# Moving the gated residual update that closes each feed-forward block from VectorE to GpSimd, with its semaphore waits and link counts

A Trainium2 kernel in raw Bass, reviewed for correctness before it was run.

## The reference

~~~python
import numpy as np
import jax
import jax.numpy as jnp
def _softmax(x, axis=-1):
    return jax.nn.softmax(x, axis=axis)
def _gelu(x):
    return jax.nn.gelu(x, approximate=True)
def _silu(x):
    return jax.nn.silu(x)
def _sigmoid(x):
    return jax.nn.sigmoid(x)
def _layernorm(x, axis=-1, eps=1e-05):
    m = jnp.mean(x, axis=axis, keepdims=True)
    v = jnp.var(x, axis=axis, keepdims=True)
    return (x - m) / jnp.sqrt(v + eps)
def _scatter_add(tgt, idx, src, axis=0):
    return tgt.at[idx].add(src)
def _segment_sum(src, seg, n):
    return jax.ops.segment_sum(src, seg, n)
kernel_name = 'mk_flamingo_gated_d2_seqx_r8_bc422d'
def setup_inputs(seed: int=0):
    np.random.seed(seed)
    _w = jnp.asarray
    def _rec_inputs():
        import jax
        import jax.numpy as jnp
        _rk = jax.random.key(seed)
        x = 7.22e-05 + 1 * jax.random.normal(jax.random.fold_in(_rk, 1), (16, 56, 128), jnp.float32)
        _lenS = 56 - jax.random.randint(jax.random.fold_in(_rk, 7), (16,), 0, max(1, 56 // 4) + 1, jnp.int32)
        _lenS2 = 1500 - jax.random.randint(jax.random.fold_in(_rk, 8), (16,), 0, max(1, 1500 // 4) + 1, jnp.int32)
        _ctx_1024P = jax.random.normal(jax.random.fold_in(_rk, 11), (16, 16, 128), jnp.float32)
        _ctx_1024c = jax.random.dirichlet(jax.random.fold_in(_rk, 511), 0.3 * jnp.ones((16,), jnp.float32), (16, 1500))
        _ctx_1024t = jnp.einsum('bsk,bkd->bsd', _ctx_1024c, _ctx_1024P)
        _ctx_1024t = _ctx_1024t * jax.lax.rsqrt(jnp.mean(jnp.square(_ctx_1024t)) + 1e-12) * 0.953939
        ctx_1024 = 4.13588e-05 + 0.999923 * (_ctx_1024t + 0.3 * jax.random.normal(jax.random.fold_in(_rk, 611), (16, 1500, 128), jnp.float32))
        _validS = jnp.arange(56)[None, :] < _lenS[:, None]
        _validS2 = jnp.arange(1500)[None, :] < _lenS2[:, None]
        _causal = jnp.tril(jnp.ones((56, 56), dtype=bool))
        mask_BxSxS2_ik1 = jnp.where(jnp.broadcast_to(_validS2[:, None, :], (16, 56, 1500)), 1, 0).astype(jnp.int32)
        _g = jax.random.normal(jax.random.fold_in(_rk, 9001), (2, 2), jnp.float32)
        _g = jnp.sign(_g) * jnp.maximum(jnp.abs(_g), 1.0) + (_g == 0) * 1.0
        g_xattn = _g[0]
        g_ffn = _g[1]
        return (x, ctx_1024, mask_BxSxS2_ik1, g_xattn, g_ffn)
    x, ctx_1024, mask_BxSxS2_ik1, g_xattn, g_ffn = _rec_inputs()
    def _L0_xattn_setup():
        import jax, jax.numpy as jnp
        import numpy as np
        D_MODEL = 128
        NUM_HEADS = 16
        HEAD_DIM = D_MODEL // NUM_HEADS
        B, S = (4, 256)
        key = jax.random.key(seed)
        ks = jax.random.split(key, 11)
        scale = 1.0 / np.sqrt(D_MODEL)
        return {'query': jax.random.normal(ks[0], (B, S, D_MODEL), jnp.float32), 'key': jax.random.normal(ks[1], (B, S, D_MODEL), jnp.float32), 'value': jax.random.normal(ks[2], (B, S, D_MODEL), jnp.float32), 'Wq': jax.random.normal(ks[3], (D_MODEL, D_MODEL), jnp.float32) * scale, 'bq': jnp.zeros((D_MODEL,), jnp.float32), 'Wk': jax.random.normal(ks[4], (D_MODEL, D_MODEL), jnp.float32) * scale, 'bk': jnp.zeros((D_MODEL,), jnp.float32), 'Wv': jax.random.normal(ks[5], (D_MODEL, D_MODEL), jnp.float32) * scale, 'bv': jnp.zeros((D_MODEL,), jnp.float32), 'Wo': jax.random.normal(ks[6], (D_MODEL, D_MODEL), jnp.float32) * scale, 'bo': jnp.zeros((D_MODEL,), jnp.float32)}
    _L0_xattn_all = _L0_xattn_setup()
    _L0_xattn_in = {k: v for k, v in _L0_xattn_all.items() if k in ('Wq', 'bq', 'Wk', 'bk', 'Wv', 'bv', 'Wo', 'bo')}
    del _L0_xattn_all
    def _L0_ffn_setup():
        import jax, jax.numpy as jnp
        import numpy as np
        TOP_K = 2
        key = jax.random.key(seed)
        ks = jax.random.split(key, 6)
        B, S, D, F, E = (2, 256, 128, 512, 8)
        sd = 1.0 / np.sqrt(D)
        sf = 1.0 / np.sqrt(F)
        return {'x': jax.random.normal(ks[0], (B, S, D), jnp.float32), 'gate_w': jax.random.normal(ks[1], (D, E), jnp.float32) * sd, 'w1': jax.random.normal(ks[2], (E, D, F), jnp.float32) * sd, 'b1': jax.random.normal(ks[3], (E, F), jnp.float32) * 0.01, 'w2': jax.random.normal(ks[4], (E, F, D), jnp.float32) * sf, 'b2': jax.random.normal(ks[5], (E, D), jnp.float32) * 0.01}
    _L0_ffn_all = _L0_ffn_setup()
    _L0_ffn_in = {k: v for k, v in _L0_ffn_all.items() if k in ('gate_w', 'w1', 'b1', 'w2', 'b2')}
    del _L0_ffn_all
    def _L1_xattn_setup():
        import jax, jax.numpy as jnp
        import numpy as np
        B, S, D, H = (2, 256, 128, 16)
        HD = D // H
        key = jax.random.key(seed)
        ks = jax.random.split(key, 12)
        s = 1.0 / np.sqrt(D)
        return {'query': jax.random.normal(ks[0], (B, S, D), jnp.float32), 'key': jax.random.normal(ks[1], (B, S, D), jnp.float32), 'value': jax.random.normal(ks[2], (B, S, D), jnp.float32), 'mask': jax.random.randint(ks[3], (B, S, S), 0, 2, jnp.int32), 'wq_kernel': jax.random.normal(ks[4], (D, D), jnp.float32) * s, 'wq_bias': jnp.zeros((D,), jnp.float32), 'wk_kernel': jax.random.normal(ks[5], (D, D), jnp.float32) * s, 'wk_bias': jnp.zeros((D,), jnp.float32), 'wv_kernel': jax.random.normal(ks[6], (D, D), jnp.float32) * s, 'wv_bias': jnp.zeros((D,), jnp.float32), 'wo_kernel': jax.random.normal(ks[7], (D, D), jnp.float32) * s, 'wo_bias': jnp.zeros((D,), jnp.float32)}
    _L1_xattn_all = _L1_xattn_setup()
    _L1_xattn_in = {k: v for k, v in _L1_xattn_all.items() if k in ('wq_kernel', 'wq_bias', 'wk_kernel', 'wk_bias', 'wv_kernel', 'wv_bias', 'wo_kernel', 'wo_bias')}
    del _L1_xattn_all
    def _L1_ffn_setup():
        import jax, jax.numpy as jnp
        import numpy as np
        B, S, D, E, H, K = (4, 256, 128, 8, 64, 2)
        key = jax.random.key(seed)
        ks = jax.random.split(key, 11)
        sc = 0.02
        return {'x': jax.random.normal(ks[0], (B, S, D), dtype=jnp.float32), 'gate_W': jax.random.normal(ks[1], (D, E), dtype=jnp.float32) * sc, 'W1': jax.random.normal(ks[2], (E, D, H), dtype=jnp.float32) * sc, 'b1': jnp.zeros((E, H), dtype=jnp.float32), 'W2': jax.random.normal(ks[3], (E, H, D), dtype=jnp.float32) * sc, 'b2': jnp.zeros((E, D), dtype=jnp.float32), 'Ws1': jax.random.normal(ks[4], (D, H), dtype=jnp.float32) * sc, 'bs1': jnp.zeros((H,), dtype=jnp.float32), 'Ws2': jax.random.normal(ks[5], (H, D), dtype=jnp.float32) * sc, 'bs2': jnp.zeros((D,), dtype=jnp.float32), 'route_scale': jnp.ones((), dtype=jnp.float32)}
    _L1_ffn_all = _L1_ffn_setup()
    _L1_ffn_in = {k: v for k, v in _L1_ffn_all.items() if k in ('gate_W', 'W1', 'b1', 'W2', 'b2', 'Ws1', 'bs1', 'Ws2', 'bs2', 'route_scale')}
    del _L1_ffn_all
    return {'x': x, 'ctx_1024': ctx_1024, 'mask_BxSxS2_ik1': mask_BxSxS2_ik1, 'g_xattn': g_xattn, 'g_ffn': g_ffn, 'L0_xattn_Wq': _L0_xattn_in['Wq'], 'L0_xattn_bq': _L0_xattn_in['bq'], 'L0_xattn_Wk': _L0_xattn_in['Wk'], 'L0_xattn_bk': _L0_xattn_in['bk'], 'L0_xattn_Wv': _L0_xattn_in['Wv'], 'L0_xattn_bv': _L0_xattn_in['bv'], 'L0_xattn_Wo': _L0_xattn_in['Wo'], 'L0_xattn_bo': _L0_xattn_in['bo'], 'L0_ffn_gate_w': _L0_ffn_in['gate_w'], 'L0_ffn_w1': _L0_ffn_in['w1'], 'L0_ffn_b1': _L0_ffn_in['b1'], 'L0_ffn_w2': _L0_ffn_in['w2'], 'L0_ffn_b2': _L0_ffn_in['b2'], 'L1_xattn_wq_kernel': _L1_xattn_in['wq_kernel'], 'L1_xattn_wq_bias': _L1_xattn_in['wq_bias'], 'L1_xattn_wk_kernel': _L1_xattn_in['wk_kernel'], 'L1_xattn_wk_bias': _L1_xattn_in['wk_bias'], 'L1_xattn_wv_kernel': _L1_xattn_in['wv_kernel'], 'L1_xattn_wv_bias': _L1_xattn_in['wv_bias'], 'L1_xattn_wo_kernel': _L1_xattn_in['wo_kernel'], 'L1_xattn_wo_bias': _L1_xattn_in['wo_bias'], 'L1_ffn_gate_W': _L1_ffn_in['gate_W'], 'L1_ffn_W1': _L1_ffn_in['W1'], 'L1_ffn_b1': _L1_ffn_in['b1'], 'L1_ffn_W2': _L1_ffn_in['W2'], 'L1_ffn_b2': _L1_ffn_in['b2'], 'L1_ffn_Ws1': _L1_ffn_in['Ws1'], 'L1_ffn_bs1': _L1_ffn_in['bs1'], 'L1_ffn_Ws2': _L1_ffn_in['Ws2'], 'L1_ffn_bs2': _L1_ffn_in['bs2'], 'L1_ffn_route_scale': _L1_ffn_in['route_scale']}
def reference(x, ctx_1024, mask_BxSxS2_ik1, g_xattn, g_ffn, L0_xattn_Wq, L0_xattn_bq, L0_xattn_Wk, L0_xattn_bk, L0_xattn_Wv, L0_xattn_bv, L0_xattn_Wo, L0_xattn_bo, L0_ffn_gate_w, L0_ffn_w1, L0_ffn_b1, L0_ffn_w2, L0_ffn_b2, L1_xattn_wq_kernel, L1_xattn_wq_bias, L1_xattn_wk_kernel, L1_xattn_wk_bias, L1_xattn_wv_kernel, L1_xattn_wv_bias, L1_xattn_wo_kernel, L1_xattn_wo_bias, L1_ffn_gate_W, L1_ffn_W1, L1_ffn_b1, L1_ffn_W2, L1_ffn_b2, L1_ffn_Ws1, L1_ffn_bs1, L1_ffn_Ws2, L1_ffn_bs2, L1_ffn_route_scale):
    import jax
    import jax.numpy as jnp
    def _L0_xattn_ref(query, key, value, Wq, bq, Wk, bk, Wv, bv, Wo, bo):
        import jax, jax.numpy as jnp
        import numpy as np
        D_MODEL = 128
        NUM_HEADS = 16
        HEAD_DIM = D_MODEL // NUM_HEADS
        B, S = (4, 256)
        b = query.shape[0]
        def split_heads(x):
            return x.reshape(b, -1, NUM_HEADS, HEAD_DIM).transpose(0, 2, 1, 3)
        q = split_heads(query @ Wq.T + bq)
        k = split_heads(key @ Wk.T + bk)
        v = split_heads(value @ Wv.T + bv)
        scores = jnp.einsum('bhqd,bhkd->bhqk', q, k) / np.sqrt(HEAD_DIM)
        weights = jax.nn.softmax(scores, axis=-1)
        out = jnp.einsum('bhqk,bhkd->bhqd', weights, v)
        out = out.transpose(0, 2, 1, 3).reshape(b, -1, D_MODEL)
        return out @ Wo.T + bo
    def _L0_ffn_ref(x, gate_w, w1, b1, w2, b2):
        import jax, jax.numpy as jnp
        import numpy as np
        TOP_K = 2
        B, S, D = x.shape
        T = B * S
        xf = x.reshape(T, D)
        gate_scores = jax.nn.softmax(xf @ gate_w, axis=-1)
        topk_scores, topk_idx = jax.lax.top_k(gate_scores, TOP_K)
        topk_scores = topk_scores / jnp.sum(topk_scores, axis=-1, keepdims=True)
        h = jax.nn.gelu(jnp.einsum('td,edf->etf', xf, w1) + b1[:, None, :], approximate=False)
        y = jnp.einsum('etf,efd->etd', h, w2) + b2[:, None, :]
        tok = jnp.arange(T)
        y_sel = y[topk_idx.T, tok[None, :]]
        out = jnp.einsum('kt,ktd->td', topk_scores.T, y_sel)
        return out.reshape(B, S, D)
    def _L1_xattn_ref(query, key, value, mask, wq_kernel, wq_bias, wk_kernel, wk_bias, wv_kernel, wv_bias, wo_kernel, wo_bias):
        import jax, jax.numpy as jnp
        import numpy as np
        B, S, D, H = (2, 256, 128, 16)
        HD = D // H
        b = query.shape[0]
        def split_heads(x):
            return x.reshape(b, -1, H, HD).transpose(0, 2, 1, 3)
        q = split_heads(query @ wq_kernel + wq_bias)
        k = split_heads(key @ wk_kernel + wk_bias)
        v = split_heads(value @ wv_kernel + wv_bias)
        scores = jnp.einsum('bhqd,bhkd->bhqk', q, k) / jnp.sqrt(jnp.float32(HD))
        m = mask[:, None, :, :]
        scores = jnp.where(m == 0, jnp.float32(-1000000000.0), scores)
        attn = jax.nn.softmax(scores, axis=-1)
        out = jnp.einsum('bhqk,bhkd->bhqd', attn, v)
        out = out.transpose(0, 2, 1, 3).reshape(b, -1, D)
        return out @ wo_kernel + wo_bias
    def _L1_ffn_ref(x, gate_W, W1, b1, W2, b2, Ws1, bs1, Ws2, bs2, route_scale):
        import jax, jax.numpy as jnp
        import numpy as np
        B, S, D, E, H, K = (4, 256, 128, 8, 64, 2)
        scores = jax.nn.sigmoid(x @ gate_W) * route_scale
        topk_scores, topk_idx = jax.lax.top_k(scores, K)
        topk_w = topk_scores / topk_scores.sum(-1, keepdims=True)
        onehot = jax.nn.one_hot(topk_idx, E, dtype=x.dtype)
        gate_full = jnp.einsum('bsk,bske->bse', topk_w, onehot)
        h = jax.nn.gelu(jnp.einsum('bsd,edh->bseh', x, W1) + b1, approximate=False)
        y = jnp.einsum('bseh,ehd->bsed', h, W2) + b2
        expert_out = jnp.einsum('bse,bsed->bsd', gate_full, y)
        shared = jax.nn.gelu(x @ Ws1 + bs1, approximate=False) @ Ws2 + bs2
        return expert_out + shared
    x = x + jnp.tanh(g_xattn[0]) * _L0_xattn_ref(_layernorm(x, axis=-1), ctx_1024, ctx_1024, L0_xattn_Wq, L0_xattn_bq, L0_xattn_Wk, L0_xattn_bk, L0_xattn_Wv, L0_xattn_bv, L0_xattn_Wo, L0_xattn_bo)
    x = x + jnp.tanh(g_ffn[0]) * _L0_ffn_ref(_layernorm(x, axis=-1), L0_ffn_gate_w, L0_ffn_w1, L0_ffn_b1, L0_ffn_w2, L0_ffn_b2)
    x = x + jnp.tanh(g_xattn[1]) * _L1_xattn_ref(_layernorm(x, axis=-1), ctx_1024, ctx_1024, mask_BxSxS2_ik1, L1_xattn_wq_kernel, L1_xattn_wq_bias, L1_xattn_wk_kernel, L1_xattn_wk_bias, L1_xattn_wv_kernel, L1_xattn_wv_bias, L1_xattn_wo_kernel, L1_xattn_wo_bias)
    x = x + jnp.tanh(g_ffn[1]) * _L1_ffn_ref(_layernorm(x, axis=-1), L1_ffn_gate_W, L1_ffn_W1, L1_ffn_b1, L1_ffn_W2, L1_ffn_b2, L1_ffn_Ws1, L1_ffn_bs1, L1_ffn_Ws2, L1_ffn_bs2, L1_ffn_route_scale)
    return x
_drawn_inputs = setup_inputs
def setup_inputs(seed=0):
    import zlib
    import numpy as np
    out = dict(_drawn_inputs(seed))
    spreads = {'g_ffn': (-1.0, 0.6),
     'L0_xattn_bq': (0.0, 0.1),
     'L0_xattn_bk': (0.0, 0.8),
     'L0_xattn_bv': (0.0, 0.1),
     'L0_xattn_bo': (0.0, 0.1),
     'L1_xattn_wq_bias': (0.0, 0.462),
     'L1_xattn_wk_bias': (0.0, 0.8),
     'L1_xattn_wv_bias': (0.0, 0.1),
     'L1_xattn_wo_bias': (0.0, 0.1),
     'L1_ffn_b1': (0.0, 0.8),
     'L1_ffn_b2': (0.0, 0.1),
     'L1_ffn_bs1': (0.0, 0.8),
     'L1_ffn_bs2': (0.0, 0.1)}
    factors = {'L0_ffn_b1': 8.0,
     'L0_ffn_b2': 8.0,
     'L1_ffn_W1': 6.591,
     'L1_ffn_W2': 6.009,
     'L1_ffn_Ws1': 4.639,
     'L1_ffn_Ws2': 4.33}
    for name, (base, spread) in spreads.items():
        noise = np.random.default_rng([zlib.crc32(name.encode()), seed]).standard_normal(out[name].shape)
        drawn = base * np.exp(spread * noise) if base else spread * noise
        out[name] = jnp.asarray(drawn.astype(out[name].dtype))
    for name, factor in factors.items():
        out[name] = (out[name] * factor).astype(out[name].dtype)
    return out
~~~

## The kernel before

This version passed the check below.

Parts that the change does not touch are left out, as marked.

~~~python
from contextlib import ExitStack
import concourse.bass as bass
from concourse import mybir
ALU = mybir.AluOpType
ACT = mybir.ActivationFunctionType
AX = mybir.AxisListType
F32 = mybir.dt.float32
F16 = mybir.dt.float16
I32 = mybir.dt.int32
LAYERS = 2
B, S, D, S2 = 16, 56, 128, 1500
H = 16
HD = D // H
PAIRS = H // 2
PR = 2 * HD
G = B // 2
T = 2 * S
NB = LAYERS * B
KT, KP = 12, 125
CH, CW = 3, 500
KPC = CW // KP
KW = 128
VW = PR + 2
MASK0 = 3 * PR
SHIFT0 = MASK0 + S
ROWS = SHIFT0 + 2
SHIFT0_L0 = 3 * PR
ROWS_L0 = SHIFT0_L0 + 2
HALF = 64
HP = PAIRS // 2
SHW = CW // 2
RING = 4
NMAX = CH * PAIRS
MAXES_PER_KT = NMAX // KT
E_LAG = 3
AV_LAG = E_LAG + 2
QK_SCALE = 4.0
EXP_SCALE = 1.0 / (QK_SCALE * QK_SCALE * float(HD) ** 0.5)
BIG = 32768.0
EPS = 1e-5
E0, F0C = 8, 4
E1, F1 = 8, 64
NE = 8
COLS = {}
# ... lines 45 to 50 left out
NCOLS = _at
BO, GX, GF, RS, NBC = 0, 2 * D, 2 * D + 2, 2 * D + 4, 2 * D + 5
# ... lines 53 to 62 left out
def has_f(s):
    return s % 2 == 0 and 4 <= s <= NB + 2
def has_end(s):
    return s % 2 == 1 and 5 <= s <= NB + 3
def has_mask(s):
    return s == 4 or s % 2 == 0 and B <= s <= NB - 4
def sums_last(s):
    return s == NB + 1
def plain(s):
    return s < NB
def ends(s):
    return s == NB + 3
def is_batch(n):
# ... lines 76 to 88 left out
def fh_uses(s):
# ... lines 90 to 96 left out
    return uses
def fy_uses(s):
    uses = []
    if has_m(s - 1):
        uses.append((1, "ct", 1))
    if has_end(s) and not sums_last(s):
        uses += [(1, "y2", 0), (2, "y3", 1), (4, "yb", 1)]
    if is_batch(s - 2):
        uses.append((5, "sum", 1))
    if sums_last(s):
        uses += [(5, "y0", 0), (5, "y1", 1), (6, "yb", 1)]
    if has_a(s):
        uses += [(7, "y", 1)] + [(7, "y2", 0), (7, "y3", 1)] * sums_last(s) + [(9, "xT", 1), (10, "lg", 1)]
    if has_f(s):
        uses.append((7, "gT", 1))
    if has_f(s) and not sums_last(s + 1):
        uses += [(10, "y0", 0), (10, "y1", 1)]
    return sorted(uses, key=lambda u: u[0])
# ... lines 115 to 125 left out
def gelu_parts(s):
    return 0 if not has_f(s) else 4 if layer_of(s - 3) == 0 else 2
def columns_of(e):
    return slice(D * (e % 4), D * (e % 4 + 1))
def before(uses, s, freed=False):
    return sum(u[2] if freed else 1 for t in range(-1, s) for u in uses(t))
def upto(uses, s, name, freed=False):
    n = before(uses, s, freed)
    for u in uses(s):
        n += u[2] if freed else 1
        if u[1] == name:
            return n
    raise KeyError((s, name))
def links(s):
    n = 0
    if has_m(s - 1):
        n += 2
    if is_batch(s - 2):
        n += 1
    if has_q(s):
        n += 3
    if has_a(s):
        n += 2 + 3 * (layer_of(s - 2) == 0)
    if has_f(s):
        n += 6 + 3 * (layer_of(s - 3) == 1)
    if ends(s):
        n += 4
    return n
def pool_links(s):
    n = 0
    if has_q(s):
        n += 3
    if is_batch(s - 2):
        n += 1
    if has_a(s):
        n += 2
    if has_end(s) and not ends(s):
        n += 3 + plain(s) + plain(s - 1)
    return n
def opens_layer(n):
    return n in (B, B + 1)
def b_total(n, c):
    return sum(96 if layer_of(t) == 0 else 80 if opens_layer(t) and c == CH - 1 else 64 for t in range(n + 1))
def q_total(n):
    return sum(96 if layer_of(t) == 0 else 64 if opens_layer(t) else 48 for t in range(n + 1))
def qexp_total(n):
    return sum(32 if layer_of(t) == 0 else 16 for t in range(n % 2, n + 1, 2))
class Step:
    def __init__(self, s):
        self.s = s
    def at(self, f):
        return f(self.s)
STEPS = range(-1, NB + 4)
def run_steps(step):
    for s in STEPS:
        step(Step(s))
def build(nc, x, ctxT, mask, wpack, bqrow, bcast, wo, bvc, w1_0, w2_0, b2_0, w1_1, w2_1, b2_1, ws2, bs1, out):
    with ExitStack() as ctx:
        def sb(name, shape, dt=F32):
            return ctx.enter_context(nc.sbuf_tensor(name, shape, dt))
        def ps(name, shape):
            return ctx.enter_context(nc.psum_tensor(name, shape, F32))
        def sem(name):
            return ctx.enter_context(nc.semaphore(name))
        W = sb("W", [128, NCOLS])
        def w(name):
            a, b = COLS[name]
            return W[:, a:b]
        bq_row = sb("bq_row", [1, LAYERS * D])
        bc = sb("bc", [128, NBC])
        gains = sb("gains", [128, 4])
        tbo = sb("tbo", [T, LAYERS, D])
        woE = sb("woE", [128, LAYERS, 2, D])
# ... lines 199 to 213 left out
        X = sb("X", [T, G * D])
        C = sb("C", [128, S2])
# ... lines 216 to 225 left out
        V = sb("V", [128, 2, KT, PAIRS, VW])
        P = sb("P", [128, RING, PAIRS * T])
# ... lines 228 to 250 left out
        OM = sb("OM", [128, 2, T])
        rden = sb("rden", [128, T])
        ON = sb("ON", [128, 2, 2, S])
        XF = sb("XF", [T, D])
# ... lines 255 to 267 left out
        HR = sb("HR", [128, E0 * F0C, T])
# ... lines 269 to 320 left out
        block = ctx.enter_context(nc.Block())
        def apart(eng):
            eng.sem_inc(passed, 1)
        def groups(f):
# ... lines 325 to 327 left out
        mask_count = groups(lambda t: has_q(t) and t + 1 >= B)
        def xg(g):
            return X[:, D * (g % G):D * (g % G + 1)]
        maskraw_count = groups(has_mask)
# ... lines 332 to 344 left out
        def _(sp):
            sp.dma_start(W[:, 0:2 * D], wpack[:, 0:2 * D]).then_inc(wk_in, 16)
            sp.dma_start(xg(0), x[0:T, :]).then_inc(x0_in, 16)
            for c in range(CH):
                sp.dma_start(C[:, c * CW:(c + 1) * CW], ctxT[0, :, c * CW:(c + 1) * CW]).then_inc(c0_in[c], 16)
# ... lines 350 to 403 left out
            def step(st):
                s = st.s
                if has_m(s - 1):
                    sp.wait_ge(fy_free, st.at(lambda s: upto(fy_uses, s, "ct", True)))
                    apart(sp)
                    for h in range(2):
# ... lines 410 to 442 left out
                if has_k(s):
                    if s >= 0:
                        key_chunk(st, 1, 0)
                    if has_q(s) and s >= 0:
                        sp.wait_ge(fh_free, st.at(lambda s: upto(fh_uses, s, "q", True)))
                        apart(sp)
                    if s >= 1:
# ... lines 450 to 462 left out
            run_steps(step)
            sp.wait_ge(x_done, 2 * G - 1)
            sp.dma_start(out[0:(G - 1) * T, :].rearrange("(g t) d -> t g d", g=G - 1),
                         X[:, 0:(G - 1) * D].rearrange("t (g d) -> t g d", g=G - 1)).then_inc(stored, 16)
            sp.wait_ge(x_done, 2 * G)
            sp.dma_start(out[(G - 1) * T:, :], X[:, (G - 1) * D:]).then_inc(stored, 16)
            sp.wait_ge(stored, 32)
        @block.gpsimd
        def _(pool):
# ... lines 472 to 493 left out
            def low_part(st, c):
                if not has_k(st.s):
                    return
                cols = slice(c * CW, (c + 1) * CW)
                pool.wait_ge(kv_free, st.at(lambda s: upto(kv_uses, s, f"k{c}", True)))
                apart(pool)
                if st.s >= 0:
# ... lines 501 to 505 left out
            def expert_low(st, i):
                if st.s in (2, 3):
                    e = 4 * (st.s - 2) + i
                    pool.wait_ge(w1_hi, e + 1)
                    apart(pool)
                    nc.gpsimd.tensor_tensor(w1lo[:, e, :], w1raw[:, raw_columns(e)], w1hi[:, e, :], ALU.subtract
                                            ).then_inc(w1_split, 1)
            def mask_part(st, c):
                if has_q(st.s) and st.s + 1 >= B:
                    cols = slice(c * CW, (c + 1) * CW)
                    pool.wait_ge(kop_in[c], b_total(st.s, c))
                    apart(pool)
                    nc.gpsimd.tensor_copy(maskop[:, cols], maskraw[:, cols]).then_inc(maskop_done, 1)
            def step(st):
# ... lines 520 to 525 left out
                def weight_products(k):
                    if has_end(s) and not ends(s) and plain(s if k else s - 1):
                        pool.wait_ge(fy_free, upto(fy_uses, s if k else s - 1, f"y{2 * k + 1}", True))
                        apart(pool)
                        part = ysc[:, k, :, :]
                        link(nc.gpsimd.tensor_tensor(part, part, gate[:, 4 * k:4 * k + 4].unsqueeze(2).broadcast_to([T, 4, D]),
                                                     ALU.mult))
                if has_q(s):
                    pool.wait_ge(statq_done, q_count(s) + 1)
                    apart(pool)
                    link(nc.gpsimd.tensor_scalar(veq[:, :], mvq[:, 1:2], EPS, None, ALU.add))
                    link(nc.gpsimd.tensor_tensor(rsq[:, :], veq[:, :], mhalf[:, :], ALU.pow))
                    if s + 1 >= B:
                        pool.wait_ge(keep_done, mask_count(s) + 1)
                        apart(pool)
                    link(nc.gpsimd.tensor_tensor(rkq[:, :], rsq[:, :], keep[:, :], ALU.mult))
                    if s >= 1:
                        pool.wait_ge(fh_ready, upto(fh_uses, s - 2, "qT"))
                        apart(pool)
                    nc.gpsimd.tensor_scalar(xnq[:, :], xg((s + 1) // 2), mvq[:, 0:1], rkq[:, :],
                                            ALU.subtract, ALU.mult).then_inc(xnq_done, 1)
                low_part(st, 0)
                expert_low(st, 0)
# ... lines 549 to 554 left out
                if is_batch(s - 2):
                    l = layer_of(s - 2)
                    pool.wait_ge(fy_free, upto(fy_uses, s, "sum", True))
                    apart(pool)
                    if s >= 4:
                        pool.wait_ge(fy_ready, upto(fy_uses, s - 2 + (s + 1) % 2, "y"))
                        apart(pool)
                    link(nc.gpsimd.tensor_tensor(OM[:, s % 2, :], OM[:, s % 2, :], rden[:, :], ALU.mult))
                    nc.gpsimd.tensor_tensor(ON[:, :, s % 2, :], OM[:, s % 2, :].rearrange("p (r q) -> p r q", r=2),
                                            bvE[:, l, :].unsqueeze(2).broadcast_to([128, 2, S]),
                                            ALU.add).then_inc(on_done, 1)
                mask_part(st, 2)
                low_part(st, 2)
                expert_low(st, 2)
                expert_low(st, 3)
                if has_a(s):
                    pool.wait_ge(statf_done, a_count(s) + 1)
                    apart(pool)
                    link(nc.gpsimd.tensor_scalar(vef[:, :], mvf[:, 1:2], EPS, None, ALU.add))
                    link(nc.gpsimd.tensor_tensor(rsf[:, :], vef[:, :], mhalf[:, :], ALU.pow))
                    if s >= 5:
                        pool.wait_ge(fy_ready, upto(fy_uses, s - 2, "xT"))
                        apart(pool)
                    nc.gpsimd.tensor_scalar(xnf[:, :], XF[:, :], mvf[:, 0:1], rsf[:, :],
                                            ALU.subtract, ALU.mult).then_inc(xnf_done, 1)
                if has_end(s) and not ends(s):
                    pool.wait_ge(fy_free, upto(fy_uses, s if sums_last(s) else s - 1, "y1", True))
                    apart(pool)
                    y0, y1 = ysc[:, 0, 0:2, :], ysc[:, 1, 0:2, :]
                    link(nc.gpsimd.tensor_tensor(y0, y0, ysc[:, 0, 2:4, :], ALU.add))
                    pool.wait_ge(fy_free, upto(fy_uses, s, "y3", True))
                    apart(pool)
                    link(nc.gpsimd.tensor_tensor(y1, y1, ysc[:, 1, 2:4, :], ALU.add))
                    link(nc.gpsimd.tensor_tensor(y0, y0, y1, ALU.add))
                    nc.gpsimd.tensor_tensor(acc[:, 1, :], ysc[:, 0, 0, :], ysc[:, 0, 1, :], ALU.add).then_inc(ysum_done, 1)
                if has_mask(s):
                    pool.wait_ge(mask_in, 16 * (maskraw_count(s) + 1))
                    apart(pool)
                    nc.gpsimd.tensor_scalar(maskraw[:, :], maskin[:, :], 0, -BIG, ALU.is_equal, ALU.mult
                                            ).then_inc(mask_done, 1)
                assert linked[0] == pool_links(s), (s, linked[0], pool_links(s))
                if s <= NB - 3:
                    for c in range(CH):
                        cols = slice(c * CW, (c + 1) * CW)
                        if c == 0:
                            pool.wait_ge(c_in, st.at(lambda s: 16 * (s + 2)))
                            apart(pool)
                        if s >= 0:
                            pool.wait_ge(kv_ready, st.at(lambda s: upto(kv_uses, s, f"v{c}")))
                            apart(pool)
                        nc.gpsimd.tensor_copy(Chi[:, s % 2, cols], C[:, cols]).then_inc(chi_done, 1)
                        pool.wait_ge(chi_done, st.at(lambda s: CH * (s + 1) + c + 1))
                        nc.gpsimd.tensor_tensor(Clo[:, s % 2, cols], C[:, cols], Chi[:, s % 2, cols], ALU.subtract
                                                ).then_inc(ctx_split, 1)
            run_steps(step)
        @block.scalar
        def _(act):
            at = COLS["bk0"][0]
            for h in range(2):
                act.dma_start(bkp[HALF * h:HALF * (h + 1), :],
                              wpack[:, at:at + 2].rearrange("(r h p) c -> h r p c", r=PR, h=2)[h]).then_inc(bias_in, 16)
            for h in range(2):
                act.dma_start(bq_row[:, HALF * h:HALF * (h + 1)].rearrange("o (r p) -> o r p", r=PR),
                              bqrow[:, 0:D].rearrange("o (r h p) -> h o r p", r=PR, h=2)[h]).then_inc(bias_in, 16)
            act.dma_start(bq_row[:, D:], bqrow[:, D:]).then_inc(bias_in, 16)
            for c in range(CH):
                cols = slice(c * CW, (c + 1) * CW)
                act.wait_ge(c0_in[c], 16)
                nc.scalar.activation(Chi[:, 0, cols], C[:, cols], ACT.Copy).then_inc(init_chi, 1)
# ... lines 624 to 627 left out
            def early_loads(s, kt):
                if s == -1 and kt == 5:
                    act.wait_ge(fh_free, upto(fh_uses, s, "q", True))
                    queries(act, 0)
                if s == 0 and kt == 0:
# ... lines 633 to 646 left out
                if s == 0 and kt == 11:
                    act.wait_ge(bc_in, 16)
                    nc.scalar.activation(gains[:, :], bc[:, GX:GX + 4], ACT.Tanh).then_inc(init_a, 1)
            def exps(st, kt, h):
                back, tile = tile_at(kt, E_LAG)
                if not is_batch(st.s - back):
                    return
                slot = tile % RING
# ... lines 655 to 659 left out
            def products_out(s, use):
                k = int(use[1]) // 2
                act.wait_ge(fy_ready, upto(fy_uses, s, use))
                if use == "y1" and s >= 6:
                    act.wait_ge(ysum_done, end_count(s))
                nc.scalar.activation(ysc[:, k, :, :], pFY[0:T, 0:4 * D].rearrange("t (e d) -> t e d", e=4), ACT.Copy
                                     ).then_inc(fy_free, 1)
            def gelus(s):
                act.wait_ge(fh_free, before(fh_uses, s + 1, True))
                if layer_of(s - 3) == 0:
                    for part in range(4):
# ... lines 671 to 675 left out
            def step(st):
                s = st.s
                def evacuate(kt):
                    for use in [u[1] for u in kv_uses(s) if u[0] == kt]:
                        c = int(use[1])
                        act.wait_ge(kv_ready, st.at(lambda s: upto(kv_uses, s, use)))
                        if use[0] == "k":
                            if s >= 0:
# ... lines 684 to 730 left out
        def _(dve):
# ... lines 732 to 764 left out
            def key_bias():
                dve.wait_ge(bias_in, 16 * 5)
                nc.vector.tensor_scalar(bkp[:, :], bkp[:, :], QK_SCALE, None, ALU.mult).then_inc(init_b, 1)
            def other_weights():
                dve.wait_ge(w_in, 16)
# ... lines 770 to 775 left out
            def masks():
# ... lines 777 to 779 left out
                for k, (a, b) in enumerate(((0, HD), (HD, PR), (PR, PR + 1), (PR + 1, VW))):
                    nc.vector.tensor_reduce(rowmask[:, k:k + 1], ig[:, :, a:b], AX.XY, ALU.add).then_inc(init_l, 1)
                dve.wait_ge(init_l, 5)
                nc.vector.tensor_tensor(headmask[:, :], rowmask[:, 0:2], rowmask[:, 2:4], ALU.add).then_inc(init_l, 1)
            def output_biases():
                dve.wait_ge(wo_in, 16 * 8)
                dve.wait_ge(init_a, 1)
                dve.wait_ge(init_l, 6)
                for l in range(LAYERS):
                    nc.vector.tensor_scalar(tbo[:, l, :], bc[0:T, BO + l * D:BO + (l + 1) * D], gains[0:T, l:l + 1], None,
                                            ALU.mult).then_inc(init_l, 1)
                dve.wait_ge(init_l, 8)
            def links_before(s):
                return sum(links(t) for t in range(-1, s))
            def step(st):
# ... lines 795 to 803 left out
                def ready(sem_, uses, back, name):
                    dve.wait_ge(sem_, st.at(lambda s: upto(uses, s - back, name)))
                def freed(sem_, uses, back, name):
                    dve.wait_ge(sem_, st.at(lambda s: upto(uses, s - back, name, True)))
                def hidden(back, use):
                    e, t = int(use[1]), s - back
                    ready(fh_ready, fh_uses, back, use)
                    if layer_of(t - 2 if has_a(t) else t - 3) == 0:
                        nc.vector.tensor_tensor(
                            HR[:, F0C * e:F0C * (e + 1), :], pFH[:, 0:F0C * T].rearrange("p (c t) -> p c t", c=F0C),
                            w("b1_0")[:, F0C * e:F0C * (e + 1)].unsqueeze(2).broadcast_to([128, F0C, T]),
                            ALU.add).then_inc(fh_free, 1)
                    elif e == 0:
                        nc.vector.tensor_tensor(
                            HR[:, 0:4, :], pFH[:, 0:4 * T].rearrange("p (c t) -> p c t", c=4),
                            w("b1_1").unsqueeze(2).broadcast_to([128, 4, T]), ALU.add).then_inc(fh_free, 1)
                    else:
                        nc.vector.tensor_scalar(HR[0:F1, 4, :], pFH[0:F1, 0:T], bs1b[:, 0:1], None, ALU.add
                                                ).then_inc(fh_free, 1)
                def from_fh(back, use):
# ... lines 824 to 827 left out
                    elif use == "q":
# ... lines 829 to 835 left out
                        for j in range(2):
                            link(nc.vector.tensor_scalar(qhi[:, :, j, :], q, own[:, j:j + 1], None, ALU.mult))
                        for j in range(2):
                            nc.vector.scalar_tensor_tensor(out=qlo[:, :, j, :], in0=q, scalar=own[:, j:j + 1],
                                                           in1=qhi[:, :, j, :], op0=ALU.mult, op1=ALU.subtract
                                                           ).then_inc(fh_free, 1)
                    else:
                        hidden(back, use)
                def from_fy(back, use):
                    ready(fy_ready, fy_uses, back, use)
                    l = layer_of(s - back - 2)
                    if use == "ct":
                        if s > 1:
                            dve.wait_ge(shift_in, 32 * (s - 1))
                        nc.vector.tensor_copy(ct[:, :], pFY[0:2 * PAIRS, 0:T // 2].bitcast(F16)).then_inc(fy_free, 1)
                    elif use == "sum":
                        if s > 2:
                            dve.wait_ge(on_done, st.at(lambda s: s - 2))
                        nc.vector.reciprocal(rden[:, :], pFY[:, 0:T]).then_inc(fy_free, 1)
                    elif use == "y":
                        if s >= 5:
                            dve.wait_ge(xnf_done, a_count(s))
                            dve.wait_ge(fy_ready, upto(fy_uses, s - 2, "xT"))
                        nc.vector.scalar_tensor_tensor(out=xnf[:, :], in0=pFY[0:T, 0:D], scalar=gains[0:T, l:l + 1],
                                                       in1=xg((s - back - 3) // 2), op0=ALU.mult, op1=ALU.add
                                                       ).then_inc(fy_free, 1)
                        freed(fy_free, fy_uses, back, use)
                        link(nc.vector.tensor_tensor(XF[:, :], xnf[:, :], tbo[:, l, :], ALU.add))
                        link(nc.vector.bn_stats(stf[:, :], XF[:, :]), alone=True)
                        nc.vector.bn_aggr(mvf[:, :], stf[:, :]).then_inc(statf_done, 1)
                    elif use == "xT":
                        if l == 0:
                            link(nc.vector.tensor_copy(xnfT[:, :], pFY[:, 0:T]))
                            link(nc.vector.tensor_copy(xfhi[:, :], pFY[:, 0:T]))
                            nc.vector.tensor_tensor(xflo[:, :], pFY[:, 0:T], xfhi[:, :], ALU.subtract).then_inc(fy_free, 1)
                        else:
                            nc.vector.tensor_copy(xnfT[:, :], pFY[:, 0:T]).then_inc(fy_free, 1)
                    elif use == "lg":
                        nc.vector.tensor_copy(lg[:, :], pFY[0:T, 0:NE]).then_inc(fy_free, 1)
                        freed(fy_free, fy_uses, back, use)
                        if l == 0:
                            link(nc.vector.tensor_reduce(lmax[:, :], lg[:, :], AX.X, ALU.max))
                        nc.vector.tensor_scalar(lneg[:, :], lmax[:, :] if l == 0 else lg[:, 0:1], -1.0, None,
                                                ALU.mult).then_inc(logit_done, 1)
                    elif use == "gT":
                        nc.vector.tensor_copy(gateT[:, :], pFY[0:NE + 1, 0:T]).then_inc(fy_free, 1)
                    elif use == "yb":
                        l = layer_of(s - 4)
                        nc.vector.scalar_tensor_tensor(out=acc[:, 0, :], in0=pFY[0:T, 0:D], scalar=gains[0:T, 2 + l:3 + l],
                                                       in1=XF[:, :], op0=ALU.mult, op1=ALU.add).then_inc(fy_free, 1)
                    elif use in ("y1", "y3") and plain(s - back):
                        pass
                    elif use in ("y1", "y3"):
                        k = int(use[1]) // 2
                        nc.vector.tensor_tensor(ysc[:, k, :, :], pFY[0:T, 0:4 * D].rearrange("t (e d) -> t e d", e=4),
                                                gate[:, 4 * k:4 * k + 4].unsqueeze(2).broadcast_to([T, 4, D]),
                                                ALU.mult).then_inc(fy_free, 1)
                def shares(kt):
                    p = ge if layer_of(s - 3) == 0 else gp
                    if kt == 1:
                        dve.wait_ge(gexp_done, a_count(s))
                        if layer_of(s - 3) == 1:
                            link(nc.vector.tensor_scalar(g1[:, :], ge[:, :], 1.0, None, ALU.add))
                            link(nc.vector.reciprocal(g2[:, :], g1[:, :]))
                            link(nc.vector.tensor_scalar(gp[:, :], g2[:, :], bc[0:T, RS:RS + 1], None, ALU.mult))
                    if kt == 2:
                        link(nc.vector.max(out=top[:, :], in_=p[:, :]))
                    if kt == 3:
                        link(nc.vector.memset(top[:, 2:8], -1.0e30))
                        link(nc.vector.match_replace(out=rest[:, :], in_to_replace=top[:, :], in_values=p[:, :], imm_value=0.0))
                    if kt == 4:
                        link(nc.vector.tensor_tensor(gden[:, :], top[:, 0:1], top[:, 1:2], ALU.add))
                        link(nc.vector.tensor_tensor(gsp[:, :], p[:, :], rest[:, :], ALU.subtract))
                    if kt == 5:
                        link(nc.vector.reciprocal(grd[:, :], gden[:, :]))
                        nc.vector.tensor_scalar(gate[:, 0:NE], gsp[:, :], grd[:, :], None, ALU.mult).then_inc(gate_done, 1)
                def largest(m):
                    c, i = divmod(m, PAIRS)
                    p = HP * (1 - m % 2) + i // 2 if layer_of(s) == 0 else i
                    nc.vector.tensor_reduce(mx[:, s % 2, c, p:p + 1], pMX[0:T, m % 2, 0:CW], AX.X, ALU.max
                                            ).then_inc(max_done, 1)
                if s == 3:
                    dve.wait_ge(f_in, 16 * 4)
                for kt in range(KT):
# ... lines 920 to 923 left out
                    if kt == 0 and has_m(s - 1):
                        dve.wait_ge(max_done, st.at(lambda s: NMAX * s))
                        link(nc.vector.tensor_reduce(m8[:, :], mx[:, (s - 1) % 2, :, :].rearrange("t c p -> t p c"), AX.X, ALU.max))
                        if s > 1:
                            dve.wait_ge(fy_ready, st.at(lambda s: upto(fy_uses, s - 1, "ct")))
                        mh = m8[:, :].rearrange("t (h p) -> t h p", h=2)
                        link(nc.vector.tensor_scalar(cc[:, :, 0, :], mh, 1.0 / BIG, None, ALU.mult))
                        nc.vector.scalar_tensor_tensor(out=cc[:, :, 1, :], in0=cc[:, :, 0, :], scalar=-BIG, in1=mh,
                                                       op0=ALU.mult, op1=ALU.add).then_inc(cc_ready, 1)
                    for back, use in issued_before(fy_uses, s, kt):
                        if use != "ct":
                            from_fy(back, use)
                    for back, use in issued_before(fh_uses, s, kt):
                        from_fh(back, use)
                    if kt == AV_LAG and is_batch(s - 2):
                        dve.wait_ge(av_done, st.at(lambda s: KT * (s - 1)))
                        if s >= 4:
                            dve.wait_ge(on_done, st.at(lambda s: s - 3))
                        of = pO[:, 0:2 * T].rearrange("p (r j q) -> p j r q", r=2, j=2)
                        om = OM[:, s % 2, :].rearrange("p (r q) -> p r q", r=2)
                        link(nc.vector.tensor_scalar(om, of[:, 0], headmask[:, 0:1], None, ALU.mult))
                        nc.vector.scalar_tensor_tensor(out=om, in0=of[:, 1], scalar=headmask[:, 1:2], in1=om,
                                                       op0=ALU.mult, op1=ALU.add).then_inc(o_free, 1)
                    if has_m(s):
                        m = MAXES_PER_KT * kt
                        dve.wait_ge(mx_ready, st.at(lambda s: NMAX * s + m + 1))
                        largest(m)
                    if kt == 1 and has_m(s - 1):
                        from_fy(0, "ct")
                    if has_m(s):
                        m = MAXES_PER_KT * kt + 1
                        dve.wait_ge(mx_ready, st.at(lambda s: NMAX * s + m + 1))
                        largest(m)
                    if has_f(s):
                        shares(kt)
                    if ends(s) and kt == 3:
                        y0, y1 = ysc[:, 0, 0:2, :], ysc[:, 1, 0:2, :]
                        link(nc.vector.tensor_tensor(y0, y0, ysc[:, 0, 2:4, :], ALU.add))
                        link(nc.vector.tensor_tensor(y1, y1, ysc[:, 1, 2:4, :], ALU.add))
                        link(nc.vector.tensor_tensor(y0, y0, y1, ALU.add))
                        link(nc.vector.tensor_tensor(acc[:, 1, :], ysc[:, 0, 0, :], ysc[:, 0, 1, :], ALU.add))
                    if has_end(s) and kt == 11:
                        if not ends(s):
                            dve.wait_ge(ysum_done, end_count(s) + 1)
                        dve.wait_ge(fy_free, upto(fy_uses, s, "yb", True))
                        g = 2 + layer_of(s - 4)
                        nc.vector.scalar_tensor_tensor(out=xg((s - 5) // 2), in0=acc[:, 1, :],
                                                       scalar=gains[0:T, g:g + 1], in1=acc[:, 0, :],
                                                       op0=ALU.mult, op1=ALU.add).then_inc(x_done, 1)
                    if has_q(s) and kt == 1:
                        if s + 1 >= B:
                            dve.wait_ge(x_done, st.at(lambda s: (s + 1 - B) // 2 + 1))
                        if s >= 1:
                            dve.wait_ge(xnq_done, q_count(s))
                        if s == -1:
                            dve.wait_ge(x0_in, 16)
                        if s == 1:
                            dve.wait_ge(x_in, 16)
                        link(nc.vector.bn_stats(stq[:, :], xg((s + 1) // 2)), alone=True)
                        nc.vector.bn_aggr(mvq[:, :], stq[:, :]).then_inc(statq_done, 1)
                    if s == -1 and kt == 1:
                        low_context(0)
                        key_bias()
                        low_context(1)
                    if s == -1 and kt == 2:
                        low_context(2)
                    if s == -1 and kt == 5:
                        other_weights()
                        masks()
                    if has_q(s) and s + 1 >= B and kt == 2:
                        dve.wait_ge(masksum_done, st.at(lambda s: mask_count(s) + 1))
                        nc.vector.tensor_scalar(keep[:, :], masksum[:, :], -BIG * (S2 - 0.5), None, ALU.is_gt
                                                ).then_inc(keep_done, 1)
                assert linked[0] == links(s), (s, linked[0], links(s))
            run_steps(step)
        @block.tensor
        def _(pe):
# ... lines 1001 to 1009 left out
            def score_half(st, kt, h):
                back, tile = tile_at(kt, E_LAG)
                n = st.s - back
                if not is_batch(n):
                    return
                if h == 0:
# ... lines 1016 to 1019 left out
                for i in range(HP):
# ... lines 1021 to 1024 left out
                    mm = nc.tensor.matmul(pST[0:keys.stop - keys.start, h, i * T:(i + 1) * T],
                                          kop[rows, b, slot, keys],
                                          qexp[rows, b, slot, :, :].rearrange("r j q -> r (j q)"),
                                          start=True, stop=True)
                mm.then_inc(st_ready, 1)
            def weigh(st, kt):
                back, last = tile_at(kt, AV_LAG)
                if not is_batch(st.s - back) or last % 2 == 0:
                    return
                b = (st.s - back) % 2
                if last == 1:
                    pe.wait_ge(kv_free, st.at(lambda s: upto(kv_uses, s - back, "v2", True)))
                    if st.s > back:
                        pe.wait_ge(o_free, st.at(lambda s: s - back))
                for tile in (last - 1, last):
                    for r in range(2):
                        pe.wait_ge(exp_done, 2 * (KT * (st.s - back) + tile) + r + 1)
                        for g in range(4):
                            p = 4 * r + g
                            mm = nc.tensor.matmul(pO[32 * g:32 * g + VW, r * T:(r + 1) * T],
                                                  V[0:KP, b, tile, p, :], P[0:KP, tile % RING, p * T:(p + 1) * T],
                                                  start=(tile == 0 and r == 0), stop=(tile == KT - 1),
                                                  skip_group_check=True)
                    mm.then_inc(av_done, 1)
            def max_scores(st, m):
# ... lines 1050 to 1062 left out
                nc.tensor.matmul(pMX[0:T, m % 2, 0:CW], qmax[rows, b, slot, :, :].rearrange("r j q -> r (j q)"),
                                 kop[rows, b, slot, c * CW:(c + 1) * CW], start=True, stop=True).then_inc(mx_ready, 1)
            def step(st):
                s = st.s
# ... lines 1067 to 1107 left out
                def small(use):
# ... lines 1109 to 1136 left out
                    else:
# ... lines 1138 to 1145 left out
                        if l == 1 and i % 2:
                            pe.wait_ge(fy_ready, upto(fy_uses, s, f"y{i - 1}"))
                        for e in experts_of(l, i):
                            o = pFY[0:T, columns_of(e)]
# ... lines 1150 to 1158 left out
                for kt in range(KT):
# ... lines 1160 to 1198 left out
                    for use in [u[1] for u in fh_uses(s) if u[0] == kt]:
# ... lines 1200 to 1204 left out
                        elif use == "q":
# ... lines 1206 to 1213 left out
                            nc.tensor.matmul(pFH[:, 0:T], bq, keepT[:, :],
                                             start=False, stop=True).then_inc(fh_ready, 1)
                        else:
                            e = int(use[1:])
# ... lines 1218 to 1235 left out
def kernel(**inputs):
# ... lines 1237 to 1270 left out
    for name, a in arrays.items():
        a = np.ascontiguousarray(a)
        given[f"in_{name}"] = a
        args.append(nc.dram_tensor(f"in_{name}", a.shape, mybir.dt.from_np(a.dtype), kind="ExternalInput").ap())
    args.append(nc.dram_tensor("out_0", (B * S, D), F32, kind="ExternalOutput").ap())
# ... lines 1276 to 1279 left out
~~~

## The change

The closing step of each feed-forward block computes the new residual as gain times summed expert output plus `acc[:, 0, :]`. VectorE used to do it at `kt == 11`, after waiting for GpSimd's sum. The change lets GpSimd, which already makes that sum, scale it by the gain and add `acc[:, 0, :]` straight into `X`, so VectorE loses one instruction and one cross-engine wait per pair. VectorE now waits on `x_done` before it reuses `acc[:, 0, :]`, and the last pair (`ends(s)`) stays wholly on VectorE.

~~~diff
--- before.py
+++ after.py
@@ -159,9 +159,9 @@
         n += 1
     if has_a(s):
         n += 2
     if has_end(s) and not ends(s):
-        n += 3 + plain(s) + plain(s - 1)
+        n += 4 + plain(s) + plain(s - 1)
     return n
 def opens_layer(n):
     return n in (B, B + 1)
 def b_total(n, c):
@@ -586,8 +586,15 @@
                     apart(pool)
                     link(nc.gpsimd.tensor_tensor(y1, y1, ysc[:, 1, 2:4, :], ALU.add))
                     link(nc.gpsimd.tensor_tensor(y0, y0, y1, ALU.add))
                     nc.gpsimd.tensor_tensor(acc[:, 1, :], ysc[:, 0, 0, :], ysc[:, 0, 1, :], ALU.add).then_inc(ysum_done, 1)
+                    pool.wait_ge(ysum_done, end_count(s) + 1)
+                    apart(pool)
+                    g = 2 + layer_of(s - 4)
+                    link(nc.gpsimd.tensor_scalar(acc[:, 1, :], acc[:, 1, :], gains[0:T, g:g + 1], None, ALU.mult))
+                    pool.wait_ge(fy_free, upto(fy_uses, s, "yb", True))
+                    apart(pool)
+                    nc.gpsimd.tensor_tensor(xg((s - 5) // 2), acc[:, 1, :], acc[:, 0, :], ALU.add).then_inc(x_done, 1)
                 if has_mask(s):
                     pool.wait_ge(mask_in, 16 * (maskraw_count(s) + 1))
                     apart(pool)
                     nc.gpsimd.tensor_scalar(maskraw[:, :], maskin[:, :], 0, -BIG, ALU.is_equal, ALU.mult
@@ -880,8 +887,10 @@
                     elif use == "gT":
                         nc.vector.tensor_copy(gateT[:, :], pFY[0:NE + 1, 0:T]).then_inc(fy_free, 1)
                     elif use == "yb":
                         l = layer_of(s - 4)
+                        if s >= 7:
+                            dve.wait_ge(x_done, end_count(s))
                         nc.vector.scalar_tensor_tensor(out=acc[:, 0, :], in0=pFY[0:T, 0:D], scalar=gains[0:T, 2 + l:3 + l],
                                                        in1=XF[:, :], op0=ALU.mult, op1=ALU.add).then_inc(fy_free, 1)
                     elif use in ("y1", "y3") and plain(s - back):
                         pass
@@ -961,11 +970,9 @@
                         link(nc.vector.tensor_tensor(y0, y0, ysc[:, 0, 2:4, :], ALU.add))
                         link(nc.vector.tensor_tensor(y1, y1, ysc[:, 1, 2:4, :], ALU.add))
                         link(nc.vector.tensor_tensor(y0, y0, y1, ALU.add))
                         link(nc.vector.tensor_tensor(acc[:, 1, :], ysc[:, 0, 0, :], ysc[:, 0, 1, :], ALU.add))
-                    if has_end(s) and kt == 11:
-                        if not ends(s):
-                            dve.wait_ge(ysum_done, end_count(s) + 1)
+                    if ends(s) and kt == 11:
                         dve.wait_ge(fy_free, upto(fy_uses, s, "yb", True))
                         g = 2 + layer_of(s - 4)
                         nc.vector.scalar_tensor_tensor(out=xg((s - 5) // 2), in0=acc[:, 1, :],
                                                        scalar=gains[0:T, g:g + 1], in1=acc[:, 0, :],
~~~

## The check

The check is the build for the chip, then a run in the instruction-level simulator with its race detector on. The run must end, and the outputs must be finite and agree with the reference within bounds. The ways it can end:

A. it passes
B. a data race: two accesses to the same memory (SBUF, PSUM or DRAM) that nothing orders, a PSUM bank conflict among them
C. a semaphore race: a wait that different increments can meet, or an increment or clear that is not ordered with a wait and can change what the wait sees
D. deadlock or hang: instructions wait on each other for ever, whether the build finds the cycle, the simulator stops, or the run times out
E. NaN or inf turns up in an output or on the way
F. wrong values: finite, but they differ from the reference by more than the check allows
G. a read of memory that was never written or still holds another tile's data, or an access out of bounds
H. the build refuses the kernel: no space, an operand or instruction that the hardware rules do not allow, or a check of the builder such as low-precision accumulation
I. the chip stops the program with an error

## The review, before the run

Constants: NB = 32. `has_end` holds for odd s from 5 to 35. `sums_last` is s = 33 and `ends` is s = 35. GpSimd therefore closes 15 pairs (s = 5..33) and VectorE closes the sixteenth.

**Checked and found safe**
- Link count: the block now links y0, y1, y0+y1 and the scaling, which matches `n += 4 + plain(s) + plain(s - 1)`.
- `x_done`: GpSimd supplies 1..15 and VectorE the 16th. VectorE's increment follows its own `dve.wait_ge(x_done, end_count(s))` = 15 at s = 35, so SP's waits at `2 * G - 1` and `2 * G` are unambiguous.
- `acc[:, 0, :]`: GpSimd reads it after `fy_free` for "yb". VectorE's next write waits for the previous `x_done` when s >= 7.
- `acc[:, 1, :]` between GpSimd trips: the read after write is held by `ysum_done` and the link. The next trip's block follows `statf_done`, which VectorE raises after a "yb" that waited on `x_done`.
- `X`: VectorE's "y" read of the group is at s-2, before the "yb" increment GpSimd waits for. Layer-1 readers still wait on `x_done`.
- `gains`: VectorE waits `init_a` long before any `fy_free` that GpSimd waits on here, so GpSimd's read is ordered.
- Deadlock: GpSimd has already waited for "sum" (kt 5) and for `statf_done` (after "y" at kt 7) in the same step. "yb" at kt 4, or kt 6 at s = 33, adds no cycle.
- Operands are SBUF fp32 with a [T,1] scalar, as in the existing `xnf` instruction. The numerics are unchanged.

**What the removed wait also ordered**

`dve.wait_ge(ysum_done, end_count(s) + 1)` did more than guard the final add. It told VectorE that GpSimd had finished with `ysc`, `gate` and `acc[:, 1, :]`. Each needs another path now.

- `gate`, rewritten at even s, kt 5: GpSimd's `weight_products` come before `xnf_done` in its step. PE's "xT" transpose needs `xnf`, and VectorE consumes "xT" at s-1. This is ordered.
- `ysc` at s ≤ 31: written by ScalarE, whose "y1" path still waits `ysum_done`. This is ordered.
- `ysc` at s = 33, written by VectorE because `plain(33)` is false: "sum" precedes "y1" in the use list and waits `on_done` >= 31. That is GpSimd's step 32, after its step-31 sums. This is ordered, though only by luck.
- `ysc` at s = 34: `fy_uses(34)` is gT at 7, then y0 and y1 at 10. `plain(34)` is false, so VectorE writes `ysc[:, 0, :, :]`. GpSimd's sums at s = 33 read and write the same bytes. The old wait for `ysum_done` >= 15 at s = 33, kt 11 covered this.

For s = 34 no replacement path appears:
- There is no "sum", because `is_batch(32)` is false.
- There is no query and no `has_a`.
- GpSimd's `on_done` and `xnf_done` of step 33 both precede its end block, so they cannot cover it.
- GpSimd issues nothing after that block except the new scaling and `x_done`.
- The wait for `x_done` >= 15 sits in "yb" of s = 35, at kt 4, after both "y1" of s = 34 and "y3" of s = 35.

The same gap hits two more places at s = 35. "y3" rewrites `ysc[:, 1, :, :]`. At `kt == 3` VectorE writes `acc[:, 1, :]`, which GpSimd scaled and read for pair 15. Both come before the "yb" wait.

In practice GpSimd probably finishes about a step earlier, so the numbers would likely be right. No semaphore says so, however, and the race detector checks ordering.

Least trusted place: the tail, s = 33 to 35, where VectorE takes over `ysc` and `acc[:, 1, :]` from GpSimd without waiting for `ysum_done` or `x_done` = 15. The hidden lines could hold a covering wait, but nothing shown suggests one.

Chances: A 12, B 80, C 3, D 2, E 0.5, F 1, G 0.5, H 1, I 0.

Forecast: B.

## The result

The version failed with a data race.

~~~text
RaceCondition: Single-core race (core 0)
WRITE(ysc) without proper synchronization with prior op READ(ysc) which is Pool instruction #725, but this WRITE is only synchronized with Pool instructions through #724.
Prior Instruction I-3949 :  PL TensorTensor out=[dt.float32@ysc_set:[[1024, 112], [1, 256]]] in=[dt.float32@ysc_set:[[1024, 112], [1, 256]], dt.float32@ysc_set+256:[[1024, 112], [1, 256]]] op=AluOpType.add  update:S[pool_link]++1
Current Instruction I-10022 : DVE TensorTensor wait:S[fy_ready]>=205 out=[dt.float32@ysc_set:[[1024, 112], [1, 512]]] in=[dt.float32@pFY_set:[[512, 112], [1, 512]], dt.float32@gate_set:[[9, 112], [1, 4], [0, 128]]] op=AluOpType.mult  update:S[fy_free]++1
~~~

## The repair

A later version passed the same check. Against the failing version:

~~~diff
--- before.py
+++ after.py
@@ -890,18 +890,20 @@
                         l = layer_of(s - 4)
                         if s >= 7:
                             dve.wait_ge(x_done, end_count(s))
                         nc.vector.scalar_tensor_tensor(out=acc[:, 0, :], in0=pFY[0:T, 0:D], scalar=gains[0:T, 2 + l:3 + l],
                                                        in1=XF[:, :], op0=ALU.mult, op1=ALU.add).then_inc(fy_free, 1)
                     elif use in ("y1", "y3") and plain(s - back):
                         pass
                     elif use in ("y1", "y3"):
                         k = int(use[1]) // 2
+                        if k == 0 and end_count(s - back):
+                            dve.wait_ge(ysum_done, end_count(s - back))
                         nc.vector.tensor_tensor(ysc[:, k, :, :], pFY[0:T, 0:4 * D].rearrange("t (e d) -> t e d", e=4),
                                                 gate[:, 4 * k:4 * k + 4].unsqueeze(2).broadcast_to([T, 4, D]),
                                                 ALU.mult).then_inc(fy_free, 1)
                 def shares(kt):
                     p = ge if layer_of(s - 3) == 0 else gp
                     if kt == 1:
                         dve.wait_ge(gexp_done, a_count(s))
                         if layer_of(s - 3) == 1:
                             link(nc.vector.tensor_scalar(g1[:, :], ge[:, :], 1.0, None, ALU.add))
@@ -960,18 +962,19 @@
                     if kt == 1 and has_m(s - 1):
                         from_fy(0, "ct")
                     if has_m(s):
                         m = MAXES_PER_KT * kt + 1
                         dve.wait_ge(mx_ready, st.at(lambda s: NMAX * s + m + 1))
                         largest(m)
                     if has_f(s):
                         shares(kt)
                     if ends(s) and kt == 3:
+                        dve.wait_ge(x_done, end_count(s))
                         y0, y1 = ysc[:, 0, 0:2, :], ysc[:, 1, 0:2, :]
                         link(nc.vector.tensor_tensor(y0, y0, ysc[:, 0, 2:4, :], ALU.add))
                         link(nc.vector.tensor_tensor(y1, y1, ysc[:, 1, 2:4, :], ALU.add))
                         link(nc.vector.tensor_tensor(y0, y0, y1, ALU.add))
                         link(nc.vector.tensor_tensor(acc[:, 1, :], ysc[:, 0, 0, :], ysc[:, 0, 1, :], ALU.add))
                     if ends(s) and kt == 11:
                         dve.wait_ge(fy_free, upto(fy_uses, s, "yb", True))
                         g = 2 + layer_of(s - 4)
                         nc.vector.scalar_tensor_tensor(out=xg((s - 5) // 2), in0=acc[:, 1, :],
~~~

## Which parts matter

Each of these was run through the same check:

- only the part of the repair at lines 899 to 899 (from `nc.vector.tensor_tensor(ysc[:, k, :, :], pFY[0:T, 0:4 * D].rearrange("`) of the failing version: failed with a data race ("RaceCondition: Single-core race (core 0) / WRITE(acc) without proper synchronization with prior op READ(acc) which is Pool instruction #730, but this WRITE is only synchronized with Pool instructions through #728. / Prior Instruction I-3964 :  PL TensorTensor out=[dt.float32@X_set+768:[[1024, 112], [1, 128]]] in=[dt.float32@acc_set+128:[[256, 112], [1, 128]], dt.float32@acc_set:[[256, 112], [1, 128]]] op=AluOpType.add  update:S[x_done]++1")
- only the part of the repair at lines 969 to 969 (from `y0, y1 = ysc[:, 0, 0:2, :], ysc[:, 1, 0:2, :]`) of the failing version: failed with a data race, as before

## Why

**The fault.** Before the change, VectorE ran `dve.wait_ge(ysum_done, end_count(s) + 1)` at `kt == 11` of every odd step that closes a pair, except the last. At s = 33 that wait asked for 15. It guarded the final add, and it also told VectorE that GpSimd had finished reading `ysc` and writing `acc[:, 1, :]`. The change moved the add to GpSimd and narrowed the VectorE block to `if ends(s) and kt == 11:`, so the wait disappeared.

For plain steps, ScalarE writes `ysc` and still waits on `ysum_done`. When `plain(s - back)` is false, VectorE writes it, in the `elif use in ("y1", "y3"):` branch. That branch waits only for `fy_ready`.

**Reading the message.** The write covers 512 columns from offset 0 of `ysc_set`, so k = 0 and the use is "y1". Its wait is `S[fy_ready]>=205`.

The step follows by counting one per entry of `fy_uses`. The bodies of `has_m`, `has_a` and `is_batch` are left out, so their ranges are inferred from the waits that use them. Uses before step 33:

| use | count |
|---|---|
| ct | 32 |
| y2, y3, yb | 14 × 3 = 42 |
| sum | 31 |
| y, xT, lg | 15 × 3 = 45 |
| gT | 15 |
| y0, y1 | 14 × 2 = 28 |
| total | 193 |

Step 33 has nine uses, which brings the total to 202. Step 34 adds gT, y0 and y1: 203, 204, 205. So the writer is "y1" of step 34. "y1" of step 33 would be 196.

The earlier access reads 256 columns from each of offsets 0 and 256 of `ysc_set` and writes 256 columns from offset 0. This is `tensor_tensor(y0, y0, ysc[:, 0, 2:4, :], ALU.add)`, the first instruction of GpSimd's closing block. The last such block before step 34 is that of step 33.

In code order the GpSimd compute instruction just before that block is the `xnf` `tensor_scalar` of the same step. That fits "through #724": VectorE would know of it through the "xT" transpose (PE's lines for it are left out), and it knows of nothing later.

**The second race.** GpSimd's work on `acc` now goes beyond the `ysum_done` increment. Counting from #725, the block gives:
- y0, y1 and y0+y1: #725 to #727.
- the `ysum_done` sum: #728.
- the scaling: #729.
- the add into `X`: #730.

The partial run confirms this. With only the `ysum_done` wait added, the checker reported a write of `acc` ordered through #728 but not #730. The add writes `X_set+768`, which is group 6, and (33 - 5) // 2 = 14 maps to group 6. The shown text does not print the writer. The one that fits is `acc[:, 1, :]` at `kt == 3` of step 35, because "yb" already waits on `x_done`.

**The repair.** Both parts are needed, as the runs show:
- `dve.wait_ge(ysum_done, end_count(s - back))` before "y1" asks for 15 at step 34. It also precedes the step-35 "y3" write on VectorE.
- `dve.wait_ge(x_done, end_count(s))` at `kt == 3` of step 35 covers #729 and #730. Alone it comes after the `ysc` write, so the first race remains.

These waits add real order, so they cure the fault. At step 33 the first wait asks for 14, which `on_done` >= 31 in "sum" already implies. A single wait for `x_done` >= 15 before "y1" of step 34 might replace both (not run).

**Not settled.** No run shows whether the bytes were ever changed too early.

## On a chip

The engines run independently, and the Trainium skill's architecture overview calls unsynchronised access to the same memory a real hazard. If GpSimd lagged, VectorE could overwrite `ysc` or `acc[:, 1, :]` under it and spoil the final rows of group 6. Nothing shown tells whether the timing on a chip would ever let that happen.

## The review in hindsight

The review forecast B and was right, in the place the tool named. The deciding step was to ask "What the removed wait also ordered" and then look for a replacement path per buffer and per step. It found one for `gate`, for `ysc` up to s = 31 and for s = 33. It found none at s = 34: "`plain(34)` is false, so VectorE writes `ysc[:, 0, :, :]`. GpSimd's sums at s = 33 read and write the same bytes."

The count of `fy_ready` up to 205 agrees with that step. It also named the write of `acc[:, 1, :]` at `kt == 3` of step 35, which the partial run then fits. Its remark that "the numbers would likely be right" was not tested by any run.

## What to carry to other kernels

When an instruction moves to another engine and its wait is deleted, list every buffer that wait protected, not only the operands of the moved instruction, and find a new path for each one in every later step. Look hardest at the tail, where a different engine takes over a buffer: here `plain(s)` turned false and VectorE wrote what ScalarE had written. If the producer now touches a buffer after the increment that used to be its last word, the old semaphore no longer covers the reuse. The partial run with only the `ysum_done` wait still raced for that reason.
